# A change to a kernel

A Trainium2 kernel in raw Bass. Each change is traced through the code before it is run; then its result is given, and at the end why.

## The inputs

From the reference program:

~~~python
kernel_name = 'mk_seq_postln_d1_jaxref_r8_9871b7'
_drawn_inputs = setup_inputs
def setup_inputs(seed: int=0):
    np.random.seed(seed)
    _w = jnp.asarray
    def _L0_attn_setup():
        import jax, jax.numpy as jnp
        import numpy as np
        N_LAYER = 12
        N_HEAD = 16
        N_EMBD = 128
        key = jax.random.key(seed)
        k0, k1, k2 = jax.random.split(key, 3)
        B, T, C = (4, 256, N_EMBD)
        inputs_embeds = jax.random.normal(k0, (B, T, C), dtype=jnp.float32)
        Wqkv = jax.random.normal(k1, (N_LAYER, 3 * C, C), dtype=jnp.float32) * 0.0002
        bqkv = jnp.zeros((N_LAYER, 3 * C), dtype=jnp.float32)
        Wproj = jax.random.normal(k2, (N_LAYER, C, C), dtype=jnp.float32) * 0.0002
        bproj = jnp.zeros((N_LAYER, C), dtype=jnp.float32)
        return {'inputs_embeds': inputs_embeds, 'Wqkv': Wqkv, 'bqkv': bqkv, 'Wproj': Wproj, 'bproj': bproj}
    _L0_attn_in = _L0_attn_setup()
    def _L0_ffn_setup():
        import jax, jax.numpy as jnp
        import numpy as np
        DIM = 128
        HIDDEN = 384
        SCALE = 1.0 / 127.0
        def _dequant(w_int, dtype):
            return w_int.astype(dtype) * jnp.asarray(SCALE, dtype)
        key = jax.random.key(seed)
        k_x, k_g, k_u, k_d = jax.random.split(key, 4)
        x = jax.random.normal(k_x, (4, 256, DIM), dtype=jnp.float32)
        w_gate = jax.random.randint(k_g, (HIDDEN, DIM), -127, 128, dtype=jnp.int32)
        w_up = jax.random.randint(k_u, (HIDDEN, DIM), -127, 128, dtype=jnp.int32)
        w_down = jax.random.randint(k_d, (DIM, HIDDEN), -127, 128, dtype=jnp.int32)
        return {'x': x, 'w_gate': w_gate, 'w_up': w_up, 'w_down': w_down}
    _L0_ffn_in = _L0_ffn_setup()
    _d = {'L0_attn_inputs_embeds': _L0_attn_in['inputs_embeds'], 'L0_attn_Wqkv': _L0_attn_in['Wqkv'], 'L0_attn_bqkv': _L0_attn_in['bqkv'], 'L0_attn_Wproj': _L0_attn_in['Wproj'], 'L0_attn_bproj': _L0_attn_in['bproj'], 'L0_ffn_w_gate': _L0_ffn_in['w_gate'], 'L0_ffn_w_up': _L0_ffn_in['w_up'], 'L0_ffn_w_down': _L0_ffn_in['w_down']}
    _x0 = _d['L0_attn_inputs_embeds']
    _d['L0_attn_inputs_embeds'] = jax.random.normal(jax.random.fold_in(jax.random.key(seed), 1), (16, 256, 128), dtype=_x0.dtype)
    del _x0
    return _d
def setup_inputs(seed=0):
    import zlib
    import numpy as np
    out = dict(_drawn_inputs(seed))
    spreads = {'L0_attn_bqkv': (0.0, 0.8), 'L0_attn_bproj': (0.0, 0.1)}
    factors = {'L0_attn_Wqkv': 8.0, 'L0_attn_Wproj': 8.0}
    for name, (base, spread) in spreads.items():
        noise = np.random.default_rng([zlib.crc32(name.encode()), seed]).standard_normal(out[name].shape)
        drawn = base * np.exp(spread * noise) if base else spread * noise
        out[name] = jnp.asarray(drawn.astype(out[name].dtype))
    for name, factor in factors.items():
        out[name] = (out[name] * factor).astype(out[name].dtype)
    return out
~~~

## The kernel

This version passes the check below. Parts that the changes do not touch are left out, as marked.

~~~python
from contextlib import ExitStack
import numpy as np
import concourse.bass as bass
from concourse import mybir
F32 = mybir.dt.float32
F32R = mybir.dt.float32r
I32 = mybir.dt.int32
ALU = mybir.AluOpType
ACT = mybir.ActivationFunctionType
AX_X = mybir.AxisListType.X
P = 128
LAYERS = 12
BATCHES = 16
T = 256
HEADS = 16
HEAD = P // HEADS
QUAD = 32
QUADS = P // QUAD
GROUPS = 4
GB = BATCHES // GROUPS
PAIRS = BATCHES // 2
HIDDEN = 384
HC = HIDDEN // P
TILES = BATCHES * T // P
CT = 4
CHUNKS = TILES // CT
EPS = 1e-5
WARM_START = 7
LOW_LAYER = 2
SCALE_ATT = float(np.float32(1.0) / np.sqrt(np.float32(HEAD)))
SCALE_W = float(np.float32(1.0 / 127.0))
WQ, WK, WV, WP = 0, QUADS * P, (QUADS + 1) * P, (QUADS + 2) * P
BQ = (QUADS + 3) * P
BK, BV, BP = BQ + QUAD, BQ + QUAD + P, BQ + QUAD + 2 * P
WCOLS = BP + 1
C_ID, C_PROJ, C_BLK, C_HOT = 0, P, 2 * P, 2 * P + QUAD
C_ONE = C_HOT + GB
CCOLS = C_ONE + 1
S_H, S_B, S_MU, SCOLS = 0, P, 2 * P, 2 * P + 2
def build(nc, x_tok, x_chan, weights, ffn_weights, consts, out):
    x_v = x_tok.rearrange("p (t c) -> p t c", t=TILES)
    out_v = out.rearrange("(n t p) c -> n p t c", p=P, t=CT)
    with ExitStack() as ctx:
        def sb(name, shape, dt=F32):
            return ctx.enter_context(nc.sbuf_tensor(name, shape, dt))
        def sem(name):
            return ctx.enter_context(nc.semaphore(name))
        ps = ctx.enter_context(nc.psum_tensor("ps", [P, 8, 512], F32))
        WARM_BANK = 7
        HALF_BANKS = (slice(0, 4), slice(4, 8))
        GK_BANKS = (2, 3, 0, 1)
        ROWS_BANK = 6
        M_BANKS = (6, 7, 4, 5)
        H_BANKS = (0, 1, 4, 5)
        SHIFT_BANK = 3
        PAIR_BANKS = (slice(2, 4), slice(6, 8), slice(0, 2), slice(4, 6))
        A_BANKS = (0, 1, 2, 3)
        NUB_BANKS = (5, 6, 7, 6)
        Z_BANK, HT_BANK, DOWN_BANK = 4, 5, 6
        GATE_BANKS, UP_BANKS = (0, 2, 7), (1, 3, 0)
        cst = sb("cst", [P, CCOLS])
        ident = cst[:, C_ID:C_ID + P]
        project = cst[:, C_PROJ:C_PROJ + P]
        blk = cst[:, C_BLK:C_BLK + QUAD]
        one_hot = cst[:, C_HOT:C_HOT + GB]
        xt = sb("xt", [P, TILES, P + 1])
        xchan = sb("xchan", [P, BATCHES * T])
        gram_raw = sb("gram_raw", [P, BATCHES, P + 1])
        gram = sb("gram", [P, BATCHES, P])
        state_hi = sb("state_hi", [P, BATCHES, SCOLS], F32R)
        state_lo = sb("state_lo", [P, BATCHES, SCOLS], F32R)
        state_hi_f = state_hi[:].bitcast(F32)
        state_lo_f = state_lo[:].bitcast(F32)
        step = sb("step", [P, BATCHES, P])
# ... lines 75 to 80 left out
        a_cent = sb("a_cent", [P, BATCHES, P])
# ... lines 82 to 85 left out
        shift = sb("shift", [P, BATCHES, 2])
        means = sb("means", [P, GROUPS * QUAD])
        means_by_group = means[:, :].rearrange("p (g r) -> p g r", r=QUAD)[:, :, 0:2 * GB].rearrange("p g (k b) -> p g k b", k=2)
        mu0 = sb("mu0", [P, BATCHES])
# ... lines 90 to 96 left out
        fw_int = sb("fw_int", [P, 3 * HIDDEN], I32)
        wd_mean = sb("wd_mean", [P, HC])
        low_most = sb("low_most", [P, 1])
        low_flag = sb("low_flag", [1, 1], I32)
        wp_mean = sb("wp_mean", [P, 1])
        wp_cent = sb("wp_cent", [P, P])
        nu_part = sb("nu_part", [P, BATCHES])
        silu_first = sb("silu_first", [P, 1])
        xc = sb("xc", [P, 2, CT * P])
        z = sb("z", [P, 2, CT, P])
        sq = sb("sq", [P, CT, P])
        var1 = sb("var1", [P, CT])
        ve1 = sb("ve1", [P, CT])
# ... lines 110 to 125 left out
        nu_b = gram
# ... lines 127 to 133 left out
        zeros_set = sem("zeros_set")
# ... lines 135 to 142 left out
        ffn_w_ready = sem("ffn_w_ready")
# ... lines 144 to 159 left out
        shift_ready = sem("shift_ready")
# ... lines 161 to 164 left out
        step_ready = sem("step_ready")
# ... lines 166 to 170 left out
        u_done = sem("u_done")
        b_hi_ready = sem("b_hi_ready")
        b_lo_ready = sem("b_lo_ready")
        bsum_ready = sem("bsum_ready")
        wp_chain = sem("wp_chain")
        nu_part_ready = sem("nu_part_ready")
        nub_done = sem("nub_done")
        nub_ready = sem("nub_ready")
        a_done = sem("a_done")
        a_ready = sem("a_ready")
        xc_ready = sem("xc_ready")
        z_done = sem("z_done")
        z_ready = sem("z_ready")
# ... lines 184 to 200 left out
        block = ctx.enter_context(nc.Block())
        def group(tile, g):
            return tile[:, GB * g:GB * (g + 1), :]
        def loop(eng, count):
            return nc.Fori(0, count, engines=(eng.engine,), hint_back_edge=True)
        def every_layer(layer):
            for k in range(LAYERS):
                layer(k % 2, lambda per, count, k=k: per * k + count, k == LAYERS - 1, k == 0)
        def products(k):
            return ps[:, k, :].rearrange("p (b c) -> p b c", b=GB)
        def one_product(k, b):
            return ps[:, k, P * (b % GB):P * (b % GB + 1)]
        def mu_column(b):
            return means[:, QUAD * (b // GB) + b % GB:QUAD * (b // GB) + b % GB + 1]
        def by_group(part):
            return part.rearrange("p (g b) k -> p g k b", b=GB)
        def s_banks(h):
            return ps[:, HALF_BANKS[h], 0:2 * P]
        def n_banks(h):
            return ps[:, HALF_BANKS[h], 2 * P:4 * P]
        def pair_banks(e):
            return PAIR_BANKS[e % len(PAIR_BANKS)]
        halves = (slice(0, CT // 2), slice(CT // 2, CT))
        def down_half(h):
            return ps[:, (DOWN_BANK, HT_BANK)[h], :].rearrange("p (t c) -> p t c", t=CT)[:, halves[h], :]
        @block.sync
        def _(sp):
            per = TILES // PAIRS
            for i in range(0, PAIRS, 2):
                sp.dma_start(xt[:, per * i:per * (i + 1), :], x_v[:, per * i:per * (i + 1), :]).then_inc(x_in[i], 16)
            sp.dma_start(w[:, 0, :], weights[0]).then_inc(w_in[0], 16)
            sp.dma_start(cst[:, :], consts).then_inc(cst_in, 16)
            for i in range(1, PAIRS, 2):
                sp.wait_ge(x_in[i], 16)
            sp.dma_start(w[:, 1, :], weights[1]).then_inc(w_in[1], 16)
            sp.dma_start(fw_int[:, :], ffn_weights).then_inc(fw_in, 16)
            sp.dma_start(xchan[:, :], x_chan).then_inc(xchan_in, 16)
            for k in range(LAYERS - 2):
                sp.wait_ge(n_done, 2 * k + 2)
                sp.wait_ge(shift_ready, k + 1)
                sp.dma_start(w[:, k % 2, :], weights[k + 2]).then_inc(w_in[k % 2], 16)
            for c in range(CHUNKS - 1):
                sp.wait_ge(o_ready, c + 2)
                sp.dma_start(out_v[bass.ds(c, 1), :, :, :].rearrange("a p t c -> (a p) t c"),
                             o[:, bass.ds(c * (CT * P), CT * P)].rearrange("p (t c) -> p t c", t=CT)).then_inc(out_done, 16)
            for h in range(2):
                sp.wait_ge(o_ready, CHUNKS + 1 + h)
                sp.dma_start(out_v[CHUNKS - 1][:, halves[h], :],
                             o[:, (CHUNKS - 1) * CT * P:].rearrange("p (t c) -> p t c", t=CT)[:, halves[h], :]).then_inc(out_done, 16)
            sp.wait_ge(out_done, 16 * (CHUNKS + 1))
        @block.gpsimd
        def _(pool):
            nc.gpsimd.memset(shift[:, :, :], 0.0).then_inc(zeros_set, 1)
            nc.gpsimd.memset(means[:, :], 0.0).then_inc(zeros_set, 1)
            nc.gpsimd.memset(state_lo_f[:, :, S_B:SCOLS], 0.0).then_inc(b_lo_ready, PAIRS)
            nc.gpsimd.memset(minus_half[:, :], -0.5).then_inc(o_ready, 1)
            def centre(c, slot):
                nc.gpsimd.tensor_tensor(
                    xc[:, slot, :].rearrange("p (b t) -> p b t", b=2),
                    xchan[:, bass.ds(c * (CT * P), CT * P)].rearrange("p (b t) -> p b t", b=2),
                    neg_mu0[:, bass.ds(c * 2, 2)].unsqueeze(2).to_broadcast([P, 2, T]), ALU.add).then_inc(xc_ready, 1)
            def layer(s, at, last, first):
                if last:
                    pool.wait_ge(b_lo_ready, at(PAIRS, PAIRS))
                    pool.wait_ge(kdiag_ready, at(1, 1))
                    for g in range(GROUPS):
                        nc.gpsimd.tensor_tensor(group(bsum, g), state_hi_f[:, GB * g:GB * (g + 1), S_B:S_B + P],
                                                state_lo_f[:, GB * g:GB * (g + 1), S_B:S_B + P],
                                                ALU.add).then_inc(bsum_ready, 1)
                    return
                for g in range(GROUPS):
                    pool.wait_ge(step_hi_ready, at(GROUPS, g + 1))
                    nc.gpsimd.tensor_tensor(group(step_lo, g), group(step, g), group(step_hi_f, g),
                                            ALU.subtract).then_inc(step_lo_ready, 1)
                if at(1, 0) == 1:
                    pool.wait_ge(ffn_chain, 2)
                    nc.gpsimd.tensor_tensor(wgu_lo[:, :], fw[:, 0:2 * HIDDEN], wgu_hi[:, :].bitcast(F32),
                                            ALU.subtract).then_inc(ffn_w_ready, 1)
                    pool.wait_ge(xchan_in, 16)
                    pool.wait_ge(means_ready, 2)
                    centre(0, 0)
                    centre(1, 1)
            every_layer(layer)
            def rstd(n, ve, ve_ready, r, r_ready):
                pool.wait_ge(ve_ready, n + 1)
                nc.gpsimd.tensor_tensor(r[:, :], ve[:, :], minus_half[:, :], ALU.pow).then_inc(r_ready, 1)
            def rstd1_part(n):
                rstd(n, ve1, ve1_ready, rstd1, rstd1_ready)
            def norm2(n):
                rstd(n, ve2, ve2_ready, rstd2, rstd2_ready)
                pool.wait_ge(rstd2_ready, n + 1)
                nc.gpsimd.tensor_tensor(
                    o[:, bass.ds(n * (CT * P), CT * P)].rearrange("p (t c) -> p t c", t=CT), y[:, :, :],
                    rstd2[:, :].unsqueeze(2).to_broadcast([P, CT, P]), ALU.mult).then_inc(o_ready, 1)
            def chunk(c, slot, ahead=4):
                if ahead >= 2:
                    pool.wait_ge(h1_ready, (c + 1) * CT + CT)
                    rstd1_part(c + 2)
                if ahead > 0:
                    norm2(c)
                if ahead >= 4:
                    pool.wait_ge(z_done, c + 3)
                    centre(c + 4, slot)
            pool.wait_ge(o_ready, 1)
            rstd1_part(0)
            pool.wait_ge(z_done, 1)
            centre(2, 0)
            pool.wait_ge(h1_ready, CT)
            rstd1_part(1)
            pool.wait_ge(z_done, 2)
            centre(3, 1)
            for c in range(CHUNKS):
                chunk(c, c % 2, CHUNKS - 1 - c)
            for h in range(2):
                pool.wait_ge(ve2_ready, CHUNKS + h)
                nc.gpsimd.tensor_tensor(rstd2[:, halves[h]], ve2[:, halves[h]], minus_half[:, halves[h]], ALU.pow).then_inc(rstd2_ready, 1)
        @block.scalar
        def _(act):
            per = TILES // PAIRS
            for i in range(1, PAIRS, 2):
                act.dma_start(xt[:, per * i:per * (i + 1), :], x_v[:, per * i:per * (i + 1), :]).then_inc(x_in[i], 16)
            act.wait_ge(warm_set, 1)
            nc.scalar.activation(silu_first[:, :], warm[:, 0:1], ACT.Silu)
            for pair in range(PAIRS):
                act.wait_ge(gram_done, pair + 1)
                nc.scalar.mul(gram_raw[:, 2 * pair:2 * pair + 2, :],
                              ps[:, pair, 0:2 * (P + 1)].rearrange("p (b c) -> p b c", b=2), 1.0 / T).then_inc(gram_copied, 1)
            def layer(s, at, last, first):
                for g in range(GROUPS):
                    act.wait_ge(gk_done, at(GROUPS, g + 1))
                    nc.scalar.copy(group(gk, g), products(GK_BANKS[g])).then_inc(gk_ready, 1)
                for h in range(2):
                    act.wait_ge(s_done, at(2, h + 1))
                    nc.scalar.copy(s_rows[:, h, 0:2, :], s_banks(h)[:, 0:2, :]).then_inc(s_low_half_ready, 1)
                if last:
                    return
                def step_high(g):
                    act.wait_ge(step_ready, at(GROUPS, g + 1))
                    nc.scalar.copy(group(step_hi, g), group(step, g)).then_inc(step_hi_ready, 1)
                def h_high(g):
                    act.wait_ge(h_done, at(GROUPS, g + 1))
                    nc.scalar.copy(state_hi[:, GB * g:GB * (g + 1), S_H:S_H + P],
                                   products(H_BANKS[g])).then_inc(h_hi_ready, 1)
                step_high(0)
                step_high(1)
                step_high(2)
                h_high(0)
                step_high(3)
                h_high(1)
                h_high(2)
                h_high(3)
                for e in range(PAIRS):
                    two = pair_banks(e)
                    act.wait_ge(u_done, at(PAIRS, e + 1))
                    nc.scalar.copy(gram[:, 2 * e:2 * e + 2, :], ps[:, two, 0:P]).then_inc(gram_ready, 1)
                    nc.scalar.copy(state_hi[:, 2 * e:2 * e + 2, S_B:S_B + P], ps[:, two, P:2 * P]).then_inc(b_hi_ready, 1)
                    if first and e == 4:
                        act.wait_ge(fw_in, 16)
                        nc.scalar.copy(fw[:, 0:2 * HIDDEN], fw_int[:, 0:2 * HIDDEN]).then_inc(ffn_chain, 1)
                if first:
                    nc.scalar.mul(fw[:, 2 * HIDDEN:], fw_int[:, 2 * HIDDEN:], SCALE_W).then_inc(wd_scaled, 1)
                    act.wait_ge(ffn_chain, 1)
                    nc.scalar.copy(wgu_hi[:, :], fw[:, 0:2 * HIDDEN]).then_inc(ffn_chain, 1)
            every_layer(layer)
            def nub_copy(g):
                act.wait_ge(nub_done, g + 1)
                nc.scalar.copy(group(nu_b, g), products(NUB_BANKS[g])).then_inc(nub_ready, 1)
            def norm1(n, slot):
                act.wait_ge(rstd1_ready, n + 1)
                if not isinstance(n, int) or n:
                    act.wait_ge(y_ready, n)
                for t in range(CT):
                    nc.scalar.activation(h1[:, slot, t, :], z[:, slot, t, :], ACT.Copy, scale=rstd1[:, t:t + 1])\
                        .then_inc(h1_ready, 1)
            def ht_copy(n):
                act.wait_ge(ht_done, n + 1)
                nc.scalar.copy(ht_hi[:, :], ps[:, HT_BANK, :]).then_inc(ht_hi_ready, 1)
            def gate(n, j):
                act.wait_ge(gate_done, n * HC + (j + 1))
                nc.scalar.activation(sg[:, j, :], ps[:, GATE_BANKS[j], :], ACT.Silu, scale=SCALE_W).then_inc(silu_ready, 1)
            def chunk(c, slot, last=False):
                gate(c, 0)
                if not last:
                    norm1(c + 1, 1 - slot)
                gate(c, 1)
                gate(c, 2)
                if not last:
                    ht_copy(c + 1)
            nub_copy(0)
            nub_copy(1)
            norm1(0, 0)
            nub_copy(2)
            ht_copy(0)
            nub_copy(3)
            for c in range(CHUNKS):
                chunk(c, c % 2, last=c == CHUNKS - 1)
        @block.vector
        def _(dve):
            nc.vector.memset(warm[:, :], 0.0).then_inc(warm_set, 1)
            dve.wait_ge(cst_in, 16)
            nc.vector.tensor_copy(state_hi[:, :, S_B:S_B + P], ident.unsqueeze(1).to_broadcast([P, BATCHES, P])).then_inc(b_set, 1)
            nc.vector.memset(var1[:, :], 0.0).then_inc(hid_ready, HC)
            dve.wait_ge(gram_copied, PAIRS)
            dve.wait_ge(zeros_set, 2)
            nc.vector.tensor_copy(means_by_group, gram_raw[:, :, P].rearrange("p (g b) -> p g b", b=GB).unsqueeze(2)
                                  .to_broadcast([P, GROUPS, 2, GB])).then_inc(mu_ready, PAIRS)
            nc.vector.tensor_copy(mu0[:, :], gram_raw[:, :, P]).then_inc(means_ready, 1)
            nc.vector.tensor_scalar(neg_mu0[:, :], gram_raw[:, :, P], -1.0, None, ALU.mult).then_inc(means_ready, 1)
            dve.wait_ge(mu_ready, PAIRS)
            dve.wait_ge(b_set, 1)
            dve.wait_ge(b_lo_ready, PAIRS)
            def layer(s, at, last, first):
                dve.wait_ge(w_in[s], at(8, 16 - 8 * s))
                dve.wait_ge(mean_done, at(1, 1))
                nc.vector.tensor_tensor(rows[:, :], ps[:, ROWS_BANK, 0:2 * P], w[:, s, BK:BK + 2 * P],
                                        ALU.add).then_inc(rows_ready, 1)
                dve.wait_ge(rows_ready, at(1, 1))
                nc.vector.tensor_tensor(kdiag[:, :, :], rows[:, 0:P].unsqueeze(1).to_broadcast([P, GB, P]),
                                        one_hot.unsqueeze(2).to_broadcast([P, GB, P]), ALU.mult).then_inc(kdiag_ready, 1)
                if s == 1 and at(1, 0) == 1:
                    dve.wait_ge(wd_scaled, 1)
                    nc.vector.tensor_reduce(wd_mean[:, :], wd, AX_X, ALU.add).then_inc(wd_summed, 1)
                    dve.wait_ge(wd_summed, 1)
                    nc.vector.tensor_scalar(wd_mean[:, :], wd_mean[:, :], 1.0 / P, None, ALU.mult).then_inc(wd_meaned, 1)
                    dve.wait_ge(wd_meaned, 1)
                    nc.vector.tensor_tensor(wd, wd, wd_mean[:, :].unsqueeze(2).to_broadcast([P, HC, P]),
                                            ALU.subtract).then_inc(ffn_w_ready, 1)
                if at(1, 0) == LOW_LAYER:
                    dve.wait_ge(ffn_w_ready, 2)
# ... lines 430 to 444 left out
                def take_blocks(g):
                    dve.wait_ge(m_done, at(GROUPS, g + 1))
                    nc.vector.tensor_tensor(group(mt, g), ps[:, M_BANKS[g], 0:P].rearrange("p (b i) -> p b i", b=GB),
                                            blk.unsqueeze(1).to_broadcast([P, GB, QUAD]), ALU.mult).then_inc(m_ready, 1)
                def take_s(h):
                    dve.wait_ge(s_done, at(2, h + 1))
                    nc.vector.tensor_copy(s_rows[:, h, 2:4, :], s_banks(h)[:, 2:4, :]).then_inc(s_high_half_ready, 1)
                def add_identity(g):
                    if g % 2 == 0:
                        dve.wait_ge(n_done, at(2, g // 2 + 1))
                    j = g % 2
                    nc.vector.tensor_tensor(group(step, g), n_banks(g // 2)[:, :, P * j:P * (j + 1)],
                                            (project if last else ident).unsqueeze(1).to_broadcast([P, GB, P]),
                                            ALU.add).then_inc(step_ready, 1)
                for g in range(GROUPS):
                    take_blocks(g)
                take_s(0)
                take_s(1)
                dve.wait_ge(m_ready, at(GROUPS, GROUPS))
                nc.vector.tensor_tensor(bqp[:, :, :], mt[:, :, :],
                                        w[:, s, BQ:BQ + QUAD].unsqueeze(1).to_broadcast([P, BATCHES, QUAD]),
                                        ALU.mult).then_inc(bqp_ready, 1)
                dve.wait_ge(bqp_ready, at(1, 1))
                nc.vector.tensor_reduce(mbq[:, :], bqp[:, :, :], AX_X, ALU.add).then_inc(mbq_ready, 1)
                for h in range(2):
                    add_identity(2 * h)
                    add_identity(2 * h + 1)
                def take_shift():
                    dve.wait_ge(shift_done, at(1, 1))
                    if at(1, 0) == LOW_LAYER:
                        nc.vector.tensor_scalar(low_flag[:, :], ps[0:1, SHIFT_BANK, BATCHES:BATCHES + 1], 1.0, None,
                                                ALU.min).then_inc(low_flag_ready, 1)
                    nc.vector.tensor_scalar(shift[:, :, 0], ps[:, SHIFT_BANK, 0:BATCHES], w[:, s, BP:BP + 1], None,
                                            ALU.add).then_inc(shift_ready, 1)
                if last:
                    take_shift()
                    return
                for g in range(GROUPS):
                    if g == 1:
                        take_shift()
                    dve.wait_ge(h_hi_ready, at(GROUPS, g + 1))
                    nc.vector.tensor_tensor(state_lo[:, GB * g:GB * (g + 1), S_H:S_H + P], products(H_BANKS[g]),
                                            state_hi_f[:, GB * g:GB * (g + 1), S_H:S_H + P],
                                            ALU.subtract).then_inc(h_lo_ready, 1)
                dve.wait_ge(shift_ready, at(1, 1))
                for e in range(PAIRS):
                    two = pair_banks(e)
                    dve.wait_ge(b_hi_ready, at(PAIRS, e + 1))
                    place = 2 * (e % 2)
                    nc.vector.tensor_tensor(means_by_group[:, e // 2, :, place:place + 2],
                                            ps[:, two, S_MU:SCOLS].rearrange("p b k -> p k b"),
                                            shift[:, 2 * e:2 * e + 2, :].rearrange("p b k -> p k b"),
                                            ALU.add).then_inc(mu_ready, 1)
                    nc.vector.tensor_tensor(state_lo[:, 2 * e:2 * e + 2, S_B:S_B + P], ps[:, two, P:2 * P],
                                            state_hi_f[:, 2 * e:2 * e + 2, S_B:S_B + P],
                                            ALU.subtract).then_inc(b_lo_ready, 1)
            every_layer(layer)
            dve.wait_ge(shift_ready, LAYERS)
            nc.vector.tensor_tensor(nu_part[:, :], shift[:, :, 0], mu0[:, :], ALU.add).then_inc(nu_part_ready, 1)
            def a_part(g):
                dve.wait_ge(a_done, g + 1)
                nc.vector.tensor_tensor(group(a_cent, g), products(A_BANKS[g]),
                                        project.unsqueeze(1).to_broadcast([P, GB, P]), ALU.add).then_inc(a_ready, 1)
            a_part(0)
            a_part(1)
            def z_part(c, n, slot):
                dve.wait_ge(z_done, n + 1)
                nc.vector.tensor_tensor(
                    z[:, slot].rearrange("p (b t) c -> p b t c", b=2),
                    ps[:, Z_BANK, :].rearrange("p (b t c) -> p b t c", b=2, t=2),
                    nu_b[:, bass.ds(c * 2, 2), :].unsqueeze(2).to_broadcast([P, 2, 2, P]), ALU.add).then_inc(z_ready, 1)
            def var_part(n, tile, ready, y_first, square, var, var_ready, ve, ve_ready):
                dve.wait_ge(ready, n + y_first)
                for t in range(CT):
                    nc.vector.tensor_tensor_reduce(out=square[:, t, :], in0=tile[:, t, :], in1=tile[:, t, :], scale=1.0,
                                                   scalar=0.0, op0=ALU.mult, op1=ALU.add,
                                                   accum_out=var[:, t:t + 1]).then_inc(var_ready, 1)
                dve.wait_ge(var_ready, n * CT + CT)
                nc.vector.tensor_scalar(ve[:, :], var[:, :], 1.0 / P, EPS, ALU.mult, ALU.add).then_inc(ve_ready, 1)
            def var1_part(n, slot):
                var_part(n, z[:, slot], z_ready, 1, sq, var1, var1_ready, ve1, ve1_ready)
            def ht_part(n):
                dve.wait_ge(ht_hi_ready, n + 1)
                nc.vector.tensor_tensor(ht_lo[:, :], ps[:, HT_BANK, :], ht_hi[:, :].bitcast(F32),
                                        ALU.subtract).then_inc(ht_lo_ready, 1)
            def hid_part(n, j):
                dve.wait_ge(silu_ready, n * HC + (j + 1))
                dve.wait_ge(up_done, n * HC + (j + 1))
                nc.vector.scalar_tensor_tensor(hid[:, j, :], ps[:, UP_BANKS[j], :], SCALE_W, sg[:, j, :],
                                               ALU.mult, ALU.mult).then_inc(hid_ready, 1)
            def y_part(n, slot):
                dve.wait_ge(down_done, n + 1)
                dve.wait_ge(o_ready, n + 1)
                nc.vector.tensor_tensor(y[:, :, :], ps[:, DOWN_BANK, :].rearrange("p (t c) -> p t c", t=CT), h1[:, slot],
                                        ALU.add).then_inc(y_ready, 1)
            def chunk(c, slot, ahead=2):
                for j in range(HC):
                    hid_part(c, j)
                if ahead >= 1:
                    ht_part(c + 1)
                if ahead >= 2:
                    z_part(c + 2, c + 2, slot)
                    dve.wait_ge(rstd1_ready, c + 2)
                    var1_part(c + 2, slot)
                if ahead == 0:
                    return
                y_part(c, slot)
                var_part(c, y, y_ready, 2, sq2, var2, var2_ready, ve2, ve2_ready)
            dve.wait_ge(nub_ready, 1)
            z_part(0, 0, 0)
            var1_part(0, 0)
            z_part(1, 1, 1)
            dve.wait_ge(rstd1_ready, 1)
            var1_part(1, 1)
            a_part(2)
            a_part(3)
            ht_part(0)
            dve.wait_ge(nub_ready, GROUPS)
            nc.vector.memset(var2[:, :], 0.0).then_inc(y_ready, 1)
            for c in range(CHUNKS):
                chunk(c, c % 2, CHUNKS - 1 - c)
            last_slot, parts = 1, [range(CT)[part] for part in halves]
            for h in range(2):
                dve.wait_ge(down_done, CHUNKS + h)
                if h == 0:
                    dve.wait_ge(o_ready, CHUNKS)
                nc.vector.tensor_tensor(y[:, halves[h], :], down_half(h), h1[:, last_slot, halves[h]], ALU.add).then_inc(y_ready, 1)
                dve.wait_ge(y_ready, CHUNKS + 1 + h)
                for t in parts[h]:
# ... lines 574 to 576 left out
                dve.wait_ge(var2_ready, (CHUNKS - 1) * CT + parts[h][-1] + 1)
                nc.vector.tensor_scalar(ve2[:, halves[h]], var2[:, halves[h]], 1.0 / P, EPS, ALU.mult, ALU.add).then_inc(ve2_ready, 1)
            for h in range(2):
                dve.wait_ge(rstd2_ready, CHUNKS + h)
# ... lines 581 to 584 left out
        def _(pe):
            def three_pass(dst, l_hi, l_lo, r_hi, r_lo):
                nc.tensor.matmul(dst, l_hi, r_hi, start=True, stop=False)
                nc.tensor.matmul(dst, l_hi, r_lo, start=False, stop=False)
                return nc.tensor.matmul(dst, l_lo, r_hi, start=False, stop=True)
            def keep_warm(count):
                for _ in range(count):
                    nc.tensor.matmul(ps[:, WARM_BANK, 0:P], warm[:, :], warm[:, :], start=True, stop=True)
# ... lines 593 to 602 left out
            def shift_stage(s, n, low=False):
                if low:
                    pe.wait_ge(low_most_ready, 1)
                    nc.tensor.matmul(ps[0:1, SHIFT_BANK, BATCHES:BATCHES + 1], low_most[:, :], cst[:, C_ONE:C_ONE + 1],
                                     start=True, stop=True)
                pe.wait_ge(mbq_ready, n)
                nc.tensor.matmul(ps[:, SHIFT_BANK, 0:BATCHES], w[:, s, WP:WP + P], mbq[:, :], start=True, stop=True)\
                    .then_inc(shift_done, 1)
            low_part = []
            def low_parts():
                pe.wait_ge(low_flag_ready, 1)
                low_part.append(nc.values_load(low_flag[0:1, 0:1], engines=(pe.engine,), min_val=0, max_val=1))
            def layer(s, at, last_layer, first):
# ... lines 616 to 640 left out
                def rows_stage():
                    pe.wait_ge(mu_ready, at(PAIRS, PAIRS))
                    nc.tensor.matmul(ps[:, ROWS_BANK, 0:2 * P], means[:, :], w[:, s, WK:WK + 2 * P], start=True, stop=True)\
                        .then_inc(mean_done, 1)
# ... lines 645 to 695 left out
                for e in range(PAIRS):
# ... lines 697 to 702 left out
                    if e == 3:
                        pe.wait_ge(h_lo_ready, at(GROUPS, GROUPS))
                    if e >= 4:
                        pe.wait_ge(b_lo_ready, at(PAIRS, PAIRS + e - 3))
# ... lines 707 to 711 left out
            every_layer(layer)
            def a_stage(g):
                pe.wait_ge(bsum_ready, g + 1)
                pe.wait_ge(step_ready, GROUPS * (LAYERS - 1) + 2 * (g // 2) + 2)
                for b in range(GB * g, GB * (g + 1)):
                    last = nc.tensor.matmul(one_product(A_BANKS[g], b), bsum[:, b, :], step[:, b, :], start=True, stop=True)
                last.then_inc(a_done, 1)
            def nub_stage(g):
                for b in range(GB * g, GB * (g + 1)):
                    nc.tensor.matmul(one_product(NUB_BANKS[g], b), mu_column(b).to_broadcast([P, P]), step[:, b, :],
                                     start=True, stop=False)
                    last = nc.tensor.matmul(one_product(NUB_BANKS[g], b), nu_part[:, b:b + 1].to_broadcast([P, P]), project,
                                            start=False, stop=True)
                last.then_inc(nub_done, 1)
            def z_stage(c, n, slot):
                pe.wait_ge(xc_ready, n + 1)
                for t in range(CT):
                    last = nc.tensor.matmul(
                        ps[:, Z_BANK, P * t:P * (t + 1)], xc[:, slot, P * t:P * (t + 1)],
                        a_cent[:, bass.ds(c * 2 + t // 2, 1), :].rearrange("p a c -> p (a c)"), start=True, stop=True)
                last.then_inc(z_done, 1)
            def ht_stage(n, slot):
                for t in range(CT):
                    pe.wait_ge(h1_ready, n * CT + (t + 1))
                    last = nc.tensor.transpose(ps[:, HT_BANK, P * t:P * (t + 1)], h1[:, slot, t, :], ident)
                last.then_inc(ht_done, 1)
            def gate_stage(n, j, low):
                for part, bank, done in ((0, GATE_BANKS[j], gate_done), (1, UP_BANKS[j], up_done)):
                    if part == 1 and j == HC - 1:
                        pe.wait_ge(silu_ready, n * HC + 1)
                    elif part == 0 and j == 0:
                        pe.wait_ge(hid_ready, n * HC + HC)
                    col = slice(HIDDEN * part + P * j, HIDDEN * part + P * (j + 1))
                    if low:
                        three_pass(ps[:, bank, :], wgu_hi[:, col], wgu_lo[:, col], ht_hi[:, :], ht_lo[:, :])\
                            .then_inc(done, 1)
                    else:
                        nc.tensor.matmul(ps[:, bank, :], wgu_hi[:, col], ht_hi[:, :], start=True, stop=False)
                        nc.tensor.matmul(ps[:, bank, :], wgu_hi[:, col], ht_lo[:, :], start=False, stop=True)\
                            .then_inc(done, 1)
            def down_stage(n, last_chunk=False):
                pe.wait_ge(y_ready, n + 1)
                first, final = ((0, CT // 2), (CT // 2 - 1, CT - 1)) if last_chunk else ((0,), (CT - 1,))
                for j in range(HC):
                    pe.wait_ge(hid_ready, n * HC + (HC + j + 1))
                    for t in range(CT):
                        bank = HT_BANK if last_chunk and t >= CT // 2 else DOWN_BANK
                        last = nc.tensor.matmul(ps[:, bank, P * t:P * (t + 1)], hid[:, j, P * t:P * (t + 1)],
                                                wd[:, j, :], start=j == 0 and t in first, stop=j == HC - 1 and t in final)
                        if last_chunk and j == HC - 1 and t == CT // 2 - 1:
                            last.then_inc(down_done, 1)
                last.then_inc(down_done, 1)
            a_stage(0)
            a_stage(1)
            shift_stage(1, LAYERS)
            a_stage(2)
            pe.wait_ge(nu_part_ready, 1)
            nub_stage(0)
            pe.wait_ge(a_ready, 1)
            z_stage(0, 0, 0)
            pe.wait_ge(step_ready, GROUPS * LAYERS)
            nub_stage(1)
            pe.wait_ge(z_ready, 1)
            z_stage(1, 1, 1)
            a_stage(3)
            nub_stage(2)
            pe.wait_ge(a_ready, 2)
            pe.wait_ge(nub_ready, 2)
            ht_stage(0, 0)
            nub_stage(3)
            pe.wait_ge(a_ready, GROUPS)
            pe.wait_ge(ffn_w_ready, 2)
            pe.wait_ge(nub_ready, 3)
            def chunk(c, slot, low, ahead=2):
                pe.wait_ge(ht_lo_ready, c + 1)
                for j in range(HC):
                    gate_stage(c, j, low)
                if ahead >= 1:
                    ht_stage(c + 1, 1 - slot)
                if ahead >= 2:
                    pe.wait_ge(z_ready, c + 2)
                    z_stage(c + 2, c + 2, slot)
                down_stage(c, last_chunk=ahead == 0)
            def chunks(low):
                if low:
                    with loop(pe, CHUNKS // 2 - 1) as i:
                        for s in range(2):
                            chunk(i * 2 + s, s, low)
                for c in range(CHUNKS - 2 if low else 0, CHUNKS):
                    chunk(c, c % 2, low, CHUNKS - 1 - c)
            with nc.If(low_part[0] == 0):
                chunks(False)
            with nc.Else():
                chunks(True)
def lay_out(x, wqkv, bqkv, wproj, bproj, w_gate, w_up, w_down):
    f = np.float32
    wts = np.empty((LAYERS, P, WCOLS), f)
    for r in range(QUADS):
        wts[:, :, WQ + P * r:WQ + P * (r + 1)] = np.tile(wqkv[:, QUAD * r:QUAD * (r + 1)], (1, QUADS, 1))
# ... lines 811 to 822 left out
    cst = np.zeros((P, CCOLS), f)
# ... lines 824 to 826 left out
    block = head[:, None] == (np.arange(P)[:, None] // QUAD * QUAD + np.arange(QUAD)) // HEAD
    cst[:, C_BLK:C_BLK + QUAD] = block * f(T * SCALE_ATT)
    for b in range(GB):
        cst[b::QUAD, C_HOT + b] = 1.0
        cst[GB + b::QUAD, C_HOT + b] = -1.0
    cst[:, C_ONE] = 1.0
    flat = x.reshape(BATCHES * T, P)
    x_tok = np.ones((P, TILES, P + 1), f)
    x_tok[:, :, 0:P] = flat.reshape(TILES, P, P).transpose(1, 0, 2)
    return {
        "x_tok": x_tok.reshape(P, TILES * (P + 1)),
        "x_chan": np.ascontiguousarray(flat.T),
        "weights": wts,
# ... lines 840 to 842 left out
def kernel(L0_attn_inputs_embeds, L0_attn_Wqkv, L0_attn_bqkv, L0_attn_Wproj, L0_attn_bproj,
# ... lines 844 to 850 left out
    args = [nc.dram_tensor(n, a.shape, mybir.dt.from_np(a.dtype), kind="ExternalInput").ap() for n, a in arrays.items()]
    args.append(nc.dram_tensor("out", (BATCHES * T, P), F32, kind="ExternalOutput").ap())
# ... lines 853 to 856 left out
~~~

## The check

Each version is built for the chip and then run in the instruction-level simulator with its race detector on. The run must end, and the outputs must be finite and agree with the reference within bounds. A version can fail by a data race, a semaphore race, a deadlock, NaN or inf, wrong values, a read of memory that it has not written, or a refusal by the build. The simulator fills memory that was never written with NaN and refuses most reads of bytes that still belong to an earlier tile. The race detector takes semaphore waits and drains, with what follows from them, as order. Queue order serves between TensorE's matmuls and transposes, except in the row-tile case below; on another engine it does not order a compute instruction's write after an earlier compute instruction's read, whatever the distance. It also counts as data races, when nothing orders them, two engines on one PSUM bank and 32-partition quadrant, reads included; two matmuls from different row tiles of one tiling mode into one bank and quadrant; and two Pool instructions in which different Q7 cores both read or both write the same 16 partitions, the cores being counted from each operand's start partition. A wait on an engine's compute instruction covers its earlier compute instructions. Most reads of SBUF or PSUM bytes last written under another tensor's name are refused, padding included.

## Change 1, to the kernel above

~~~diff
--- before.py
+++ after.py
@@ -35,7 +35,8 @@
 WCOLS = BP + 1
 C_ID, C_PROJ, C_BLK, C_HOT = 0, P, 2 * P, 2 * P + QUAD
 C_ONE = C_HOT + GB
-CCOLS = C_ONE + 1
+C_OWN = C_ONE + 1
+CCOLS = C_OWN + 1
 S_H, S_B, S_MU, SCOLS = 0, P, 2 * P, 2 * P + 2
 def build(nc, x_tok, x_chan, weights, ffn_weights, consts, out):
     x_v = x_tok.rearrange("p (t c) -> p t c", t=TILES)
@@ -54,8 +55,10 @@
         H_BANKS = (0, 1, 4, 5)
         SHIFT_BANK = 3
         PAIR_BANKS = (slice(2, 4), slice(6, 8), slice(0, 2), slice(4, 6))
-        A_BANKS = (0, 1, 2, 3)
-        NUB_BANKS = (5, 6, 7, 6)
+        A_BANKS = (0, 1, 1, 6)
+        NUB_FIRST_BANK, NU_ROWS_BANK = 2, 6
+        NUB_BANKS = (0, 2, 3, 7)
+        Z_FIRST_BANK = 3
         Z_BANK, HT_BANK, DOWN_BANK = 4, 5, 6
         GATE_BANKS, UP_BANKS = (0, 2, 7), (1, 3, 0)
         cst = sb("cst", [P, CCOLS])
@@ -63,6 +66,7 @@
         project = cst[:, C_PROJ:C_PROJ + P]
         blk = cst[:, C_BLK:C_BLK + QUAD]
         one_hot = cst[:, C_HOT:C_HOT + GB]
+        own_rows = cst[:, C_OWN:C_OWN + 1]
         xt = sb("xt", [P, TILES, P + 1])
         xchan = sb("xchan", [P, BATCHES * T])
         gram_raw = sb("gram_raw", [P, BATCHES, P + 1])
@@ -100,7 +104,8 @@
         low_flag = sb("low_flag", [1, 1], I32)
         wp_mean = sb("wp_mean", [P, 1])
         wp_cent = sb("wp_cent", [P, P])
-        nu_part = sb("nu_part", [P, BATCHES])
+        nu_part = sb("nu_part", [P, GROUPS * QUAD])
+        nu_own = sb("nu_own", [P, GB, P])
         silu_first = sb("silu_first", [P, 1])
         xc = sb("xc", [P, 2, CT * P])
         z = sb("z", [P, 2, CT, P])
@@ -174,6 +179,8 @@
         bsum_ready = sem("bsum_ready")
         wp_chain = sem("wp_chain")
         nu_part_ready = sem("nu_part_ready")
+        nu_rows_done = sem("nu_rows_done")
+        nu_own_ready = sem("nu_own_ready")
         nub_done = sem("nub_done")
         nub_ready = sem("nub_ready")
         a_done = sem("a_done")
@@ -212,6 +219,10 @@
             return ps[:, k, P * (b % GB):P * (b % GB + 1)]
         def mu_column(b):
             return means[:, QUAD * (b // GB) + b % GB:QUAD * (b // GB) + b % GB + 1]
+        def nu_column(b):
+            return nu_part[:, QUAD * (b // GB) + b % GB:QUAD * (b // GB) + b % GB + 1]
+        def z_bank(n):
+            return Z_BANK if n else Z_FIRST_BANK
         def by_group(part):
             return part.rearrange("p (g b) k -> p g k b", b=GB)
         def s_banks(h):
@@ -252,6 +263,7 @@
         def _(pool):
             nc.gpsimd.memset(shift[:, :, :], 0.0).then_inc(zeros_set, 1)
             nc.gpsimd.memset(means[:, :], 0.0).then_inc(zeros_set, 1)
+            nc.gpsimd.memset(nu_part[:, :], 0.0).then_inc(zeros_set, 1)
             nc.gpsimd.memset(state_lo_f[:, :, S_B:SCOLS], 0.0).then_inc(b_lo_ready, PAIRS)
             nc.gpsimd.memset(minus_half[:, :], -0.5).then_inc(o_ready, 1)
             def centre(c, slot):
@@ -305,10 +317,10 @@
             rstd1_part(0)
             pool.wait_ge(z_done, 1)
             centre(2, 0)
+            pool.wait_ge(z_done, 2)
+            centre(3, 1)
             pool.wait_ge(h1_ready, CT)
             rstd1_part(1)
-            pool.wait_ge(z_done, 2)
-            centre(3, 1)
             for c in range(CHUNKS):
                 chunk(c, c % 2, CHUNKS - 1 - c)
             for h in range(2):
@@ -363,8 +375,11 @@
                     nc.scalar.copy(wgu_hi[:, :], fw[:, 0:2 * HIDDEN]).then_inc(ffn_chain, 1)
             every_layer(layer)
             def nub_copy(g):
-                act.wait_ge(nub_done, g + 1)
-                nc.scalar.copy(group(nu_b, g), products(NUB_BANKS[g])).then_inc(nub_ready, 1)
+                if g == 0:
+                    act.wait_ge(nub_done, 2)
+                    nc.scalar.copy(nu_b[:, 2:GB, :], products(NUB_BANKS[0])[:, 2:GB, :]).then_inc(nub_ready, 1)
+                else:
+                    nc.scalar.copy(group(nu_b, g), products(NUB_BANKS[g])).then_inc(nub_ready, 1)
             def norm1(n, slot):
                 act.wait_ge(rstd1_ready, n + 1)
                 if not isinstance(n, int) or n:
@@ -380,18 +395,21 @@
                 nc.scalar.activation(sg[:, j, :], ps[:, GATE_BANKS[j], :], ACT.Silu, scale=SCALE_W).then_inc(silu_ready, 1)
             def chunk(c, slot, last=False):
                 gate(c, 0)
+                if c == 0:
+                    gate(c, 1)
                 if not last:
                     norm1(c + 1, 1 - slot)
-                gate(c, 1)
+                if c:
+                    gate(c, 1)
                 gate(c, 2)
                 if not last:
                     ht_copy(c + 1)
-            nub_copy(0)
-            nub_copy(1)
+            act.wait_ge(nub_done, 1)
+            nc.scalar.copy(nu_b[:, 0:2, :], products(NUB_FIRST_BANK)[:, 0:2, :]).then_inc(nub_ready, 1)
             norm1(0, 0)
-            nub_copy(2)
             ht_copy(0)
-            nub_copy(3)
+            for g in range(GROUPS):
+                nub_copy(g)
             for c in range(CHUNKS):
                 chunk(c, c % 2, last=c == CHUNKS - 1)
         @block.vector
@@ -401,7 +419,7 @@
             nc.vector.tensor_copy(state_hi[:, :, S_B:S_B + P], ident.unsqueeze(1).to_broadcast([P, BATCHES, P])).then_inc(b_set, 1)
             nc.vector.memset(var1[:, :], 0.0).then_inc(hid_ready, HC)
             dve.wait_ge(gram_copied, PAIRS)
-            dve.wait_ge(zeros_set, 2)
+            dve.wait_ge(zeros_set, 3)
             nc.vector.tensor_copy(means_by_group, gram_raw[:, :, P].rearrange("p (g b) -> p g b", b=GB).unsqueeze(2)
                                   .to_broadcast([P, GROUPS, 2, GB])).then_inc(mu_ready, PAIRS)
             nc.vector.tensor_copy(mu0[:, :], gram_raw[:, :, P]).then_inc(means_ready, 1)
@@ -409,6 +427,15 @@
             dve.wait_ge(mu_ready, PAIRS)
             dve.wait_ge(b_set, 1)
             dve.wait_ge(b_lo_ready, PAIRS)
+            def a_part(g):
+                dve.wait_ge(a_done, g + 1)
+                nc.vector.tensor_tensor(group(a_cent, g), products(A_BANKS[g]),
+                                        project.unsqueeze(1).to_broadcast([P, GB, P]), ALU.add).then_inc(a_ready, 1)
+            def nu_columns():
+                dve.wait_ge(shift_ready, LAYERS)
+                nc.vector.tensor_tensor(nu_part[:, :].rearrange("p (g r) -> p g r", r=QUAD)[:, :, 0:GB],
+                                        shift[:, :, 0].rearrange("p (g b) -> p g b", b=GB),
+                                        mu0[:, :].rearrange("p (g b) -> p g b", b=GB), ALU.add).then_inc(nu_part_ready, 1)
             def layer(s, at, last, first):
                 dve.wait_ge(w_in[s], at(8, 16 - 8 * s))
                 dve.wait_ge(mean_done, at(1, 1))
@@ -466,9 +493,11 @@
                                         ALU.mult).then_inc(bqp_ready, 1)
                 dve.wait_ge(bqp_ready, at(1, 1))
                 nc.vector.tensor_reduce(mbq[:, :], bqp[:, :, :], AX_X, ALU.add).then_inc(mbq_ready, 1)
-                for h in range(2):
-                    add_identity(2 * h)
-                    add_identity(2 * h + 1)
+                add_identity(0)
+                add_identity(1)
+                if not last:
+                    add_identity(2)
+                    add_identity(3)
                 def take_shift():
                     dve.wait_ge(shift_done, at(1, 1))
                     if at(1, 0) == LOW_LAYER:
@@ -478,6 +507,10 @@
                                             ALU.add).then_inc(shift_ready, 1)
                 if last:
                     take_shift()
+                    nu_columns()
+                    add_identity(2)
+                    a_part(0)
+                    add_identity(3)
                     return
                 for g in range(GROUPS):
                     if g == 1:
@@ -499,19 +532,11 @@
                                             state_hi_f[:, 2 * e:2 * e + 2, S_B:S_B + P],
                                             ALU.subtract).then_inc(b_lo_ready, 1)
             every_layer(layer)
-            dve.wait_ge(shift_ready, LAYERS)
-            nc.vector.tensor_tensor(nu_part[:, :], shift[:, :, 0], mu0[:, :], ALU.add).then_inc(nu_part_ready, 1)
-            def a_part(g):
-                dve.wait_ge(a_done, g + 1)
-                nc.vector.tensor_tensor(group(a_cent, g), products(A_BANKS[g]),
-                                        project.unsqueeze(1).to_broadcast([P, GB, P]), ALU.add).then_inc(a_ready, 1)
-            a_part(0)
-            a_part(1)
             def z_part(c, n, slot):
                 dve.wait_ge(z_done, n + 1)
                 nc.vector.tensor_tensor(
                     z[:, slot].rearrange("p (b t) c -> p b t c", b=2),
-                    ps[:, Z_BANK, :].rearrange("p (b t c) -> p b t c", b=2, t=2),
+                    ps[:, z_bank(n), :].rearrange("p (b t c) -> p b t c", b=2, t=2),
                     nu_b[:, bass.ds(c * 2, 2), :].unsqueeze(2).to_broadcast([P, 2, 2, P]), ALU.add).then_inc(z_ready, 1)
             def var_part(n, tile, ready, y_first, square, var, var_ready, ve, ve_ready):
                 dve.wait_ge(ready, n + y_first)
@@ -553,13 +578,18 @@
             dve.wait_ge(nub_ready, 1)
             z_part(0, 0, 0)
             var1_part(0, 0)
+            dve.wait_ge(nu_rows_done, 1)
+            nc.vector.tensor_tensor(nu_own[:, :, :], products(NU_ROWS_BANK),
+                                    one_hot.unsqueeze(2).to_broadcast([P, GB, P]), ALU.mult).then_inc(nu_own_ready, 1)
+            a_part(1)
+            a_part(2)
+            ht_part(0)
+            dve.wait_ge(nub_ready, 2)
             z_part(1, 1, 1)
             dve.wait_ge(rstd1_ready, 1)
             var1_part(1, 1)
-            a_part(2)
             a_part(3)
-            ht_part(0)
-            dve.wait_ge(nub_ready, GROUPS)
+            dve.wait_ge(nub_ready, 1 + GROUPS)
             nc.vector.memset(var2[:, :], 0.0).then_inc(y_ready, 1)
             for c in range(CHUNKS):
                 chunk(c, c % 2, CHUNKS - 1 - c)
@@ -716,18 +746,33 @@
                 for b in range(GB * g, GB * (g + 1)):
                     last = nc.tensor.matmul(one_product(A_BANKS[g], b), bsum[:, b, :], step[:, b, :], start=True, stop=True)
                 last.then_inc(a_done, 1)
-            def nub_stage(g):
-                for b in range(GB * g, GB * (g + 1)):
-                    nc.tensor.matmul(one_product(NUB_BANKS[g], b), mu_column(b).to_broadcast([P, P]), step[:, b, :],
+            def nub_first():
+                for b in range(2):
+                    nc.tensor.matmul(one_product(NUB_FIRST_BANK, b), mu_column(b).to_broadcast([P, P]), step[:, b, :],
                                      start=True, stop=False)
-                    last = nc.tensor.matmul(one_product(NUB_BANKS[g], b), nu_part[:, b:b + 1].to_broadcast([P, P]), project,
+                    last = nc.tensor.matmul(one_product(NUB_FIRST_BANK, b), nu_column(b).to_broadcast([P, P]), project,
                                             start=False, stop=True)
+                last.then_inc(nub_done, 1)
+            def nu_rows():
+                nc.tensor.matmul(products(NU_ROWS_BANK), nu_part[:, :], project.unsqueeze(1).to_broadcast([P, GB, P]),
+                                 start=True, stop=False)
+                for g in range(GROUPS):
+                    r = slice(QUAD * g, QUAD * (g + 1))
+                    last = nc.tensor.matmul(ps[r, NU_ROWS_BANK, :].rearrange("p (b c) -> p b c", b=GB), means[:, r],
+                                            group(step, g), start=False, stop=True)
+                last.then_inc(nu_rows_done, 1)
+            def nub_stage():
+                pe.wait_ge(nu_own_ready, 1)
+                for g in range(GROUPS):
+                    r = slice(QUAD * g, QUAD * (g + 1))
+                    last = nc.tensor.matmul(products(NUB_BANKS[g]), own_rows[r, :].to_broadcast([QUAD, P]),
+                                            nu_own[r, :, :], start=True, stop=True)
                 last.then_inc(nub_done, 1)
             def z_stage(c, n, slot):
                 pe.wait_ge(xc_ready, n + 1)
                 for t in range(CT):
                     last = nc.tensor.matmul(
-                        ps[:, Z_BANK, P * t:P * (t + 1)], xc[:, slot, P * t:P * (t + 1)],
+                        ps[:, z_bank(n), P * t:P * (t + 1)], xc[:, slot, P * t:P * (t + 1)],
                         a_cent[:, bass.ds(c * 2 + t // 2, 1), :].rearrange("p a c -> p (a c)"), start=True, stop=True)
                 last.then_inc(z_done, 1)
             def ht_stage(n, slot):
@@ -761,39 +806,46 @@
                         if last_chunk and j == HC - 1 and t == CT // 2 - 1:
                             last.then_inc(down_done, 1)
                 last.then_inc(down_done, 1)
+            pe.wait_ge(step_ready, GROUPS * (LAYERS - 1) + 2)
+            shift_stage(1, LAYERS)
             a_stage(0)
-            a_stage(1)
-            shift_stage(1, LAYERS)
-            a_stage(2)
             pe.wait_ge(nu_part_ready, 1)
-            nub_stage(0)
+            nub_first()
             pe.wait_ge(a_ready, 1)
             z_stage(0, 0, 0)
             pe.wait_ge(step_ready, GROUPS * LAYERS)
-            nub_stage(1)
-            pe.wait_ge(z_ready, 1)
+            nu_rows()
+            a_stage(1)
+            nub_stage()
+            pe.wait_ge(a_ready, 2)
+            a_stage(2)
+            ht_stage(0, 0)
             z_stage(1, 1, 1)
             a_stage(3)
-            nub_stage(2)
-            pe.wait_ge(a_ready, 2)
+            pe.wait_ge(ffn_w_ready, 2)
+            pe.wait_ge(a_ready, 3)
             pe.wait_ge(nub_ready, 2)
-            ht_stage(0, 0)
-            nub_stage(3)
-            pe.wait_ge(a_ready, GROUPS)
-            pe.wait_ge(ffn_w_ready, 2)
-            pe.wait_ge(nub_ready, 3)
             def chunk(c, slot, low, ahead=2):
                 pe.wait_ge(ht_lo_ready, c + 1)
                 for j in range(HC):
+                    if j == 1 and not low and c == 0:
+                        pe.wait_ge(nub_ready, 1 + GROUPS)
                     gate_stage(c, j, low)
-                if ahead >= 1:
+                z_first = not low and c == 0
+                if ahead >= 1 and not z_first:
                     ht_stage(c + 1, 1 - slot)
                 if ahead >= 2:
                     pe.wait_ge(z_ready, c + 2)
                     z_stage(c + 2, c + 2, slot)
+                if z_first:
+                    ht_stage(c + 1, 1 - slot)
+                if not low and c == 0:
+                    pe.wait_ge(a_ready, GROUPS)
                 down_stage(c, last_chunk=ahead == 0)
             def chunks(low):
                 if low:
+                    pe.wait_ge(nub_ready, 1 + GROUPS)
+                    pe.wait_ge(a_ready, GROUPS)
                     with loop(pe, CHUNKS // 2 - 1) as i:
                         for s in range(2):
                             chunk(i * 2 + s, s, low)
@@ -830,6 +882,8 @@
         cst[b::QUAD, C_HOT + b] = 1.0
         cst[GB + b::QUAD, C_HOT + b] = -1.0
     cst[:, C_ONE] = 1.0
+    for b in range(GB):
+        cst[b::QUAD, C_OWN] = 1.0
     flat = x.reshape(BATCHES * T, P)
     x_tok = np.ones((P, TILES, P + 1), f)
     x_tok[:, :, 0:P] = flat.reshape(TILES, P, P).transpose(1, 0, 2)
~~~

### Trace

1. Hunks in order.
- Constants: `C_OWN`, `CCOLS`+1.
- Banks: `A_BANKS` (0,1,1,6), `NUB_FIRST_BANK` 2, `NU_ROWS_BANK` 6, `NUB_BANKS` (0,2,3,7), `Z_FIRST_BANK` 3.
- Tensors: `own_rows`, `nu_part` [P,128], `nu_own` [P,4,128]. Semaphores: `nu_rows_done`, `nu_own_ready`. Helpers: `nu_column`, `z_bank`.
- Pool: third `zeros_set` memset; `centre(3,1)` before `rstd1_part(1)`.
- ACT: first copy of batches 0-1, remaining nub copies after `ht_copy(0)`, and `gate(0,1)` before `norm1(1)`.
- DVE: `zeros_set` 3; last layer interleaves `nu_columns`, `add_identity(2)`, `a_part(0)`, `add_identity(3)`; new tail order.
- PE: `nub_first`, `nu_rows`, new `nub_stage`, new order, waits moved into chunk 0.
- Host: `C_OWN` rows set.

2. `nu_part` initialization. Pool clears it and DVE waits `zeros_set` 3, the total of three Pool increments. `nu_columns` then fills columns 32g..32g+3, as `nu_column(b)` expects. PE reads after `nu_part_ready` 1, which follows both writers. The only printed `zeros_set` wait is the changed one.

3. Last layer, first half. PE waits `step_ready` 4*11+2=46, so `add_identity(0)` and `(1)` have read banks 0-3. The shift matmul writes bank 3, and `a_stage(0)` writes bank 0. DVE is then in `take_shift` (bank 3), `nu_columns`, and `add_identity(2)` (banks 4-7). `shift_stage` needs only `mbq_ready` 12, issued before `add_identity(0)`, so there is no cycle. `a_part(0)` needs `a_done` 1, which depends on `bsum_ready` 1 and 46 only. PE next writes bank 2 in `nub_first` after `nu_part_ready`, and bank 3 in `z_stage(0)` after `a_ready` 1, past the shift read. No bank of 4-7 is touched by these calls until `step_ready` 48.

4. `nu_rows`, bank 6. The first matmul has K=128, M=128, N=4*128=512 fp32, one full bank, start=True. Four matmuls follow with `means[:, r]` (M=32) onto partitions 32g, start=False. Does each accumulate? The first write set the bits of all columns in all quadrants, so each adds. All use the full 128 rows and differ only in column tile, so queue order holds. Each 32-row output starts at 0/32/64/96.

5. Values. Row 32g+k, block b holds nu_part[col 32g+k]·project + means[col 32g+k]·step[4g+b]. The diagonal k=b is exactly the old nub row. `one_hot` is +1 on rows k=b and -1 on rows 4+b. Would the -1 rows leak? `own_rows` is 1 only at `cst[b::QUAD]` for b in 0..3, and 0 on rows 4..7; those entries are finite. The K=32 product therefore selects row 32g+b for block b and broadcasts it over 128 partitions. The result equals the old one up to fp32 rounding.

6. `nub_stage` banks. g=0..3 use row tiles 0,32,64,96 and banks 0,2,3,7, no bank shared between row tiles. Earlier readers: bank 0 by `a_part(0)`, bank 3 by `z_part(0)`, both before `nu_own` on DVE. Bank 2 is read by ACT's first copy. PE waits `nu_own_ready` 1; DVE issued that after `dve.wait_ge(nub_ready, 1)`, so the ACT read is covered. Bank 7's identity reads are covered by 48. The earlier K=128 writes to these banks are also ordered through that wait.

7. The increment for all four sits on g=3. The Trainium skill's TensorE page states that matmuls complete in program order, even across packed tiles, so `nub_done` 2 covers g=0..2. ACT waits it in `nub_copy(0)`, and the later copies inherit it.

8. A banks. `a_stage(1)` writes bank 1 and is read by `a_part(1)`; PE waits `a_ready` 2 before `a_stage(2)` reuses bank 1. `a_stage(3)` takes bank 6, whose `nu_own` read finished before `nub_stage`. Is `a_part(3)` still reading bank 6 when `down_stage(0)` writes it? `pe.wait_ge(a_ready, GROUPS)` stands before it in the non-low path, and before the loop in the low path.

9. Deadlock walk. ACT: `nub_done` 1, copy, `norm1(0)` needs `rstd1_ready` 1 from Pool, needing `var1_part(0)`, needing `nub_ready` 1 and `z_done` 1. DVE then needs `nu_rows_done`, with PE at `nu_rows` after 48, already given. PE `ht_stage(0)` needs `h1_ready` 4; ACT gives it without `nub_done` 2. DVE `ht_part(0)` needs `ht_hi_ready`, then `nub_ready` 2, given by ACT after `ht_copy(0)`. `z_stage(1)` needs `xc_ready` 2, old. `a_part(3)` needs `a_done` 4, which PE issues without waiting for DVE's `var1_part(1)`. The chain ends.

10. Pool order. `centre(3,1)` after `z_done` 2 overwrites `xc` slot 1, read by `z_stage(1)`. `z_done` 2 depends on `rstd1_part(0)`, already issued. `rstd1_part(1)` keeps `h1_ready` 4, protecting `rstd1` from overwrite. `xc_ready` still counts 3 and 4 in chunk order.

11. `nu_b` coverage. `nub_ready`: 1 for batches 0-1, 2 for 2-3, then 3,4,5. `z_part(1)` uses batches 2-3 after 2. `z_part(2)` uses 4-5 after DVE's wait for 5. PE used `gram`, the same tensor, before `nub_first`, so the `nub_done` wait covers those reads.

12. Chunk 0 on PE. `gate_stage(0,0)` writes banks 0 and 1: `nub_ready` 2 covers ACT's bank 0 read, `a_ready` 3 covers bank 1. j=1 writes 2 and 3 after `nub_ready` 5; j=2 writes 7 and 0, the latter after `silu_ready` 1. ACT's `gate(0,1)` before `norm1(1)` needs `gate_done` 2, which needs ACT copies already done. `norm1(1)` needs `y_ready` 1 from the DVE memset, before DVE's chunk 0. `z_stage(2)` needs `z_ready` 2, so bank 4 is read; `ht_stage(1)` writes bank 5 after `ht_lo_ready` 1. The dropped `z_ready` 1 wait guarded bank 4 reuse; z 0 is now in bank 3.

13. Middle and last chunks. c=3: z 5 in bank 4, order ht then z, as before. c=7: `down_stage` halves in 6 and 5, unchanged. In the low loop n is `i*2+s+2`, never zero. `Z_BANK if n` takes the truth of a loop expression; an ordinary object is true and gives bank 4, but how the builder treats it is unseen. The new `c == 0` tests on PE are shielded by `not low`.

14. Operands and space. Stationary step-0 broadcast had a precedent in `mu_column(b).to_broadcast`; `nu_own` takes one PSUM and one SBUF input on DVE. Growth is 448+2048+4 bytes per partition; the total cannot be formed from printed tensors. Parts of `layer` and its stages are left out, including any late `keep_warm` call; nothing is assumed there.

15. Weighing. No printed line yields a fault. The riskiest new access is `nub_stage` overwriting bank 2 while ACT may read `nub_first`; `pe.wait_ge(nu_own_ready, 1)`, behind DVE's `nub_ready` 1, closes it. Residual doubt lies in the truth test on n and the unseen space total. The forecast is a pass.

Verdict before the run: it passes the check (chance of passing: 86 in 100).

### Result

The version was refused by the build.

~~~text
ValueError: Cannot take boolean of RuntimeValue at compile time! Try & or | instead
  line 851, in chunks: chunk(i * 2 + s, s, low)
  line 839, in chunk: z_stage(c + 2, c + 2, slot)
  line 775, in z_stage: ps[:, z_bank(n), P * t:P * (t + 1)], xc[:, slot, P * t:P * (t + 1)],
  line 225, in z_bank: return Z_BANK if n else Z_FIRST_BANK
~~~

## Trying a fix

Step 13 flagged `Z_BANK if n`. In the low loop `chunk(i * 2 + s, s, low)` passes a RuntimeValue, so added `z_bank` asks for its boolean at lines 775 and 225. The repair must pick bank 3 only for Python integer 0; other added tests use integers or stand behind `not low`.

~~~diff
--- before.py
+++ after.py
@@ -223,5 +223,5 @@
             return nu_part[:, QUAD * (b // GB) + b % GB:QUAD * (b // GB) + b % GB + 1]
         def z_bank(n):
-            return Z_BANK if n else Z_FIRST_BANK
+            return Z_FIRST_BANK if isinstance(n, int) and n == 0 else Z_BANK
         def by_group(part):
             return part.rearrange("p (g b) k -> p g k b", b=GB)
~~~

The type test stops before any comparison when n is a loop expression, and those calls have chunk numbers of at least 2, so `Z_BANK` is right. Calls with 0 still choose `Z_FIRST_BANK` on both engines. The patch adds no wait, count or storage. A hidden second fault could still show in the rest of the low path or in the run, such as the quadrant writes of `nu_rows`; the traced waits make that less likely. Chance of passing: 87 in 100.

The patched version passed the check.

The run confirms the patched version: it builds and passes the whole check, though it was not run on a chip. The patch cures the fault and gives up nothing of the change: bank 3 still serves the call with `n` 0, and no wait is added. That `nu_rows` raised no complaint shows only that it passes together with the other hunks; none was tested alone.

## Why change 1 failed

The rule comes from the message: a Python conditional expression takes the truth of its condition while the kernel is built, and a RuntimeValue, here one made from the index of `nc.Fori`, has none then. Before the change `z_stage` named `Z_BANK` outright and used `c` and `n` only in arithmetic and `bass.ds`, so nothing in it asked for a truth. The unrolled path passes Python integers and never trips the rule.

On a chip. The build refuses this version, so no program exists and nothing reaches a chip.

The trace in hindsight. Step 13 reached the place and let it go. It quoted `Z_BANK if n`, saw that `n` is a loop expression in the low loop, then reasoned that "an ordinary object is true and gives bank 4" and called the builder's treatment unseen. That the value is never zero does not help, because the builder refuses the truth test itself. The printed code held a hint: `norm1` guards its test with `if not isinstance(n, int) or n:`, which keeps a non-int from reaching a truth test. The nearby `c == 0` tests were shielded by `not low`, as step 13 itself noted; `z_bank` had no such shield. Step 15 kept the truth test as residual doubt, but its sentence "No printed line yields a fault" is false: the added line in `z_bank` is that fault, and the forecast of a pass rested on missing it.

To carry over. When a change makes Python take the truth of an index, by `if`, `and`, `or` or `not`, follow every caller, and check whether any passes an index from `nc.Fori` or a value computed from one: where that is a RuntimeValue, its truth cannot be taken at build time, whatever values it would hold.
